# A change to a kernel

A Trainium2 kernel in raw Bass. Each change is traced through the code before it is run; then its result is given, and at the end why.

## The inputs

From the reference program:

~~~python
kernel_name = 'mk_flamingo_gated_d4_seqx_r8_309f21'
~~~

The reference program's inputs, by name, type and shape:

~~~text
x: float32 [2, 512, 128]
ctx_1024: float32 [2, 77, 128]
mask_Bx1xSxS2_if1: int32 [2, 1, 512, 77]
g_xattn: float32 [4]
g_ffn: float32 [4]
L0_xattn_w_sim: float32 [384]
L0_xattn_b_sim: float32 [1]
L0_xattn_W_qv: float32 [512, 128]
L0_xattn_b_qv: float32 [128]
L0_ffn_w1_shared: float32 [128, 512]
L0_ffn_w2_shared: float32 [512, 128]
L0_ffn_w1_routed: float32 [8, 128, 512]
L0_ffn_w2_routed: float32 [8, 512, 128]
L0_ffn_w_router: float32 [128, 8]
L1_xattn_Wq: float32 [128, 1024]
L1_xattn_Wk: float32 [128, 1024]
L1_xattn_Wv: float32 [128, 1024]
L1_xattn_Wo: float32 [1024, 128]
L1_ffn_w1: float32 [512, 128]
L1_ffn_b1: float32 [512]
L1_ffn_w2: float32 [128, 512]
L1_ffn_b2: float32 [128]
L2_xattn_Wq: float32 [128, 128]
L2_xattn_Wk: float32 [128, 128]
L2_xattn_Wv: float32 [128, 128]
L2_xattn_Wo: float32 [128, 128]
L2_xattn_bo: float32 [128]
L2_ffn_w_gate: float32 [512, 128]
L2_ffn_w_up: float32 [512, 128]
L2_ffn_w_down: float32 [128, 512]
L3_xattn_Wq: float32 [128, 128]
L3_xattn_bq: float32 [128]
L3_xattn_Wk: float32 [128, 128]
L3_xattn_bk: float32 [128]
L3_xattn_Wv: float32 [128, 128]
L3_xattn_bv: float32 [128]
L3_ffn_Wr: float32 [128, 8]
L3_ffn_br: float32 [8]
L3_ffn_W1: float32 [8, 128, 512]
L3_ffn_b1: float32 [8, 512]
L3_ffn_W2: float32 [8, 512, 128]
L3_ffn_b2: float32 [8, 128]
~~~

## The kernel

This version passes the check below. Parts that the changes do not touch are left out, as marked.

~~~python
from contextlib import ExitStack
import numpy as np
import concourse.bass as bass
from concourse import mybir
ALU = mybir.AluOpType
ACT = mybir.ActivationFunctionType
F32 = mybir.dt.float32
BF16 = mybir.dt.bfloat16
F32R = mybir.dt.float32r
I32 = mybir.dt.int32
U32 = mybir.dt.uint32
AX = mybir.AxisListType.X
RMAX = bass.bass_isa.ReduceOp.max
RADD = bass.bass_isa.ReduceOp.add
P = 128
B, SEQ, D = 2, 512, 128
TB = SEQ // P
T = B * TB
R = 77
E = 8
FF = 512
C = FF // P
H = 16
HR = H * R
CH = -(-HR // P)
HB = 512 // R
HEADS = [(h, min(h + HB, H)) for h in range(0, H, HB)]
DH1, DH2 = 64, D // H
# ... lines 29 to 42 stand in the diff
    def __init__(self, banks, full, free, keys):
        self.banks, self.full_sems, self.free_sems = banks, full, free
        self.use = {k: (i % len(banks), i // len(banks)) for i, k in enumerate(keys)}
        assert len(self.use) == len(keys)
    def bank(self, key):
        return self.banks[self.use[key][0]]
    def full(self, key):
        return self.full_sems[self.use[key][0]]
    def free(self, key):
        return self.free_sems[self.use[key][0]]
# ... lines 53 to 56 left out
    def filled(self, key):
        return self.full(key), self.use[key][1] + 1
    def freed(self, key):
        return self.free(key), self.use[key][1] + 1
def bank_keys():
    s = ["cb0"]
    o = []
# ... lines 64 to 78 stand in the diff
    s += [("sh", 0, c) for c in range(C)]
    t += [("v2", b, i) for b in range(B) for i in range(len(TCH))]
# ... lines 81 to 88 left out
    for layer in ("L1x", "L2x"):
# ... lines 90 to 108 left out
    t += [("lnT", "L3x", b) for b in range(B)]
    s += [("s3", b) for b in range(B)]
# ... lines 111 to 117 stand in the diff
    return s, t, o
def program(nc, a, out):
    ctx = ExitStack()
    with ctx:
        def sb(name, shape, dt=F32):
            return ctx.enter_context(nc.sbuf_tensor(name, shape, dt))
        def sem(name):
            return ctx.enter_context(nc.semaphore(name))
        x = sb("x", [P, T, D])
        ctx_rows = sb("ctx_rows", [R, B, D])
        ctxT = sb("ctxT", [P, B, R])
        gates = sb("gates", [P, 8])
        simw = sb("simw", [P, 3])
        b_sim = sb("b_sim", [1, 1])
        wqv0 = sb("wqv0", [P, 4, D])
# ... lines 133 to 137 left out
        wqT1 = sb("wqT1", [P, H * DH1 // P, D])
        wkv1 = sb("wkv1", [P, 2, H * DH1])
        wo1 = sb("wo1", [P, H * DH1 // P, D])
# ... lines 141 to 149 left out
        wr3 = sb("wr3", [P, E])
        br3 = sb("br3", [1, E])
        b1_3 = sb("b1_3", [P, E, C])
        ident = sb("ident", [P, P])
        identb = sb("identb", [P, P], BF16)
        ones = sb("ones", [P, P])
        iota8 = sb("iota8", [P, E])
        iotaj = sb("iotaj", [P, NB])
# ... lines 158 to 166 stand in the diff
        n1 = sb("n1", [P, B, CH, D])
# ... lines 168 to 171 left out
        m3 = sb("m3", [P, B * R])
        cb3 = sb("cb3_row", [1, B * R])
# ... lines 174 to 181 left out
        wsc = sb("wsc", [P, 20])
# ... lines 183 to 189 stand in the diff
        att_all = sb("att_all", [P, B * TB * (R + P)])
        att = att_all[:, 0:B * TB * R].rearrange("p (b t r) -> p b t r", b=B, t=TB)
        attT = att_all[0:R, B * TB * R:].rearrange("r (b n) -> r b n", b=B)
# ... lines 193 to 195 left out
        hqT, prodT = hq_prod[:, 0, :, :], hq_prod[:, 1, :, :]
        bat = sb("bat", [P, B, 12])
        wb0 = sb("wb0", [P, B, D])
# ... lines 199 to 210 left out
        pos = sb("pos", [P, K2, T], U32)
        eidf = sb("eidf", [P, NB])
        eid = sb("eid", [P, NB], U32)
        hT = sb("hT", [P, 2, C, TB * P])
        acc = sb("acc", [P, B, TB, D])
# ... lines 216 to 219 left out
        hmax = sb("hmax", [P, B * C + 2])
# ... lines 221 to 227 stand in the diff
        b1s = sb("b1s", [P, B, C])
        pr = sb("pr", [P, 3, HR])
# ... lines 230 to 235 left out
        guT = hqb[:, :, :].rearrange("p c n -> p (c n)").rearrange("p (t c k) -> p t c k", t=T, c=C)
# ... lines 237 to 242 stand in the diff
        w2s = acc[:, :, :, :].rearrange("p b t d -> p b (t d)")
# ... lines 244 to 257 stand in the diff
               hq_prod[:, :, :, :].rearrange("p w b n -> p (w b n)")[:, 0:HR]]
        b2_flat = m1[:, :, :].rearrange("p b n -> p (b n)")[0:1, 0:E * D]
# ... lines 260 to 265 left out
                        [sem(f"{name}{i}_free") for i in range(len(part))], keys)
# ... lines 267 to 275 stand in the diff
            return ld_sem[name], 16 * DMAS[name]
        const_ready = sem("const_ready")
        pool_step = sem("pool_step")
# ... lines 279 to 282 left out
        zero_ready = sem("zero_ready")
        xg_zero = sem("xg_zero")
        taken_ready = sem("taken_ready")
        pos_ready = sem("pos_ready")
        eid_ready = sem("eid_ready")
        scattered = sem("scattered")
# ... lines 289 to 300 stand in the diff
        bmax_ready = sem("bmax_ready")
# ... lines 302 to 308 stand in the diff
        p_exp = sem("p_exp")
# ... lines 310 to 322 left out
        x_final = sem("x_final")
# ... lines 324 to 329 stand in the diff
            if n % TB == TB - 1:
                return O.filled((layer, n // TB))
# ... lines 332 to 335 left out
        def _(sp):
            def ld(name, dst, src):
# ... lines 338 to 351 stand in the diff
            ld("l1x", wqT1[:, :, :], a["wqT1"])
            ld("l1x", wo1[:, :, :], a["wo1"])
# ... lines 354 to 357 left out
            ld("l3x", row_bv3[:, :], a["bv3"])
            ld("shared", experts[:, E, 0, :], a["w1_s"])
# ... lines 360 to 366 stand in the diff
            ld("l1f", b2_1[:, :], a["b2_1"].partition_broadcast(P))
            ld("l2f", fw_gu[:, :, :], a["fw_gu"])
# ... lines 369 to 372 left out
            def weights(j):
                if j >= NW:
                    sp.wait_ge(*O.filled(("dn", j - NW)))
                e = sp.value_load(eid[0:1, j:j + 1], min_val=0, max_val=E - 1)
                sp.dma_start(experts[:, j % NW, :, :].rearrange("p w n -> p (w n)"),
# ... lines 378 to 394 stand in the diff
            sp.wait_ge(*O.filled(("L1x", B - 1)))
            ld("l3f", b2_flat, a["b2_3"])
            outr = out.rearrange("b (t p) d -> p (b t) d", p=P)
            for b in range(B):
                sp.wait_ge(x_final, b + 1)
                sp.dma_start(outr[:, b * TB:b * TB + TB, :], x[:, b * TB:b * TB + TB, :]).then_inc(stored, 16)
            sp.wait_ge(stored, 16 * B)
        @block.gpsimd
# ... lines 403 to 422 stand in the diff
            pool.tensor_copy(identb[:, :], ident[:, :]).then_inc(const_ready, 1)
# ... lines 424 to 432 stand in the diff
            def add_bias(layer, bias, gate):
                first = (B + 1) * (layer == "L2x")
# ... lines 435 to 438 left out
                for b in range(B):
                    rows = x[:, b * TB:b * TB + TB, :]
# ... lines 441 to 443 left out
            def weight_totals():
                pool.wait_ge(wstat_ready, 1)
                pool.partition_all_reduce(wall[:, 0:2], wstat[:, 0:2], P, RMAX)
                pool.partition_all_reduce(wall[:, 2:5], wstat[:, 2:5], P, RADD).then_inc(wall_ready, 1)
            def normalise(layer):
                for n in range(T):
                    pool.wait_ge(p_recip, T * (layer == "L2x") + n + 1)
                    v = pr4[n % 4].rearrange("p (h r) -> p h r", h=H)
                    pool.tensor_tensor(v, v, psums[:, n % 4, 1, :].unsqueeze(2).to_broadcast([P, H, R]),
# ... lines 453 to 480 stand in the diff
                act.wait_ge(*ring_.filled(key))
                act.activation(dst, src, ACT.Copy).then_inc(ring_.free(key), 1)
            def copy_chunks(key, dst, c0, c1):
                bank = TR.bank(key)
                act.wait_ge(*TR.filled(key))
# ... lines 486 to 491 left out
                ins.then_inc(TR.free(key), 1)
            def transposed(layer, b):
                copy_out(TR, ("lnT", layer, b), lnTf[:, b * SEQ:b * SEQ + SEQ], TR.bank(("lnT", layer, b))[:, :])
# ... lines 495 to 500 stand in the diff
                for i in range(3):
# ... lines 502 to 507 left out
            for b in range(B):
                act.wait_ge(*S.freed(("sim", b)))
                act.activation(att[:, b, :, :], att[:, b, :, :], ACT.Exp).then_inc(att_exp, 1)
# ... lines 511 to 531 stand in the diff
            act.activation(k3T[:, :], S.bank("k3")[:, 0:B * R], ACT.Identity, bias=b3x[:, 1:2]).then_inc(S.free("k3"), 1)
# ... lines 533 to 566 left out
            def attention(layer, scale):
                base = T * (layer == "L2x")
# ... lines 569 to 623 left out
            for b in range(B):
                act.wait_ge(*S.freed(("s3", b)))
                act.activation(att[:, b, :, :], att[:, b, :, :], ACT.Exp, scale=D ** -0.5).then_inc(att_exp, 1)
# ... lines 627 to 633 stand in the diff
                    key = ("h3", b, c)
                    act.wait_ge(*S.filled(key))
                    act.activation(hT[:, b, c, :], S.bank(key)[:, :], ACT.Relu,
                                   bias=b1s[:, b, c:c + 1]).then_inc(S.free(key), 1)
        @block.tensor
        def _(pe):
            def acquire(ring_, key):
# ... lines 641 to 652 stand in the diff
                bank = acquire(TR, key)[:, :].bitcast(BF16)
                pe.wait_ge(xq_ready, B * (layer == "L2f") + b + 1)
                for t in range(TB):
                    ins = pe.transpose(bank[:, t * P:t * P + P], xqb[:, b * TB + t, :], identb[:, :])
                ins.then_inc(TR.full(key), 1)
# ... lines 658 to 679 left out
            pe.wait_ge(*S.freed("cb0"))
# ... lines 681 to 693 stand in the diff
                    for h in range(h0, h1):
                        p0, c = DH1 * (h // NK1), h % NK1
# ... lines 696 to 701 stand in the diff
                pe.matmul(bank[:, 0:1], ones[:, :], bat[:, b, 2:3], start=True, stop=True)
                for t in range(TB):
# ... lines 704 to 730 stand in the diff
                pe.wait_ge(*S.freed("k3"))
                pe.matmul(bank[:, 0:B * R], w3x[:, 0, :], k3T[:, :], start=True, stop=True)
                pe.matmul(bank[0:1, B * R:2 * B * R], b3x[:, 0:1], k3T[:, :], start=True, stop=True).then_inc(S.full("m3"), 1)
                bank = acquire(S, "v3")
                for b in range(B):
# ... lines 736 to 744 stand in the diff
                    ins = pe.matmul(bank[:, t * E:t * E + E], lnT[:, b * TB + t, :], w_router[:, :], start=True, stop=True)
# ... lines 746 to 751 stand in the diff
            pe.matmul(bank[:, 0:T * E], before[:, :], takenf, start=True, stop=False)
            for i in range(1, T):
                pe.matmul(bank[:, i * E:T * E], onesb[:, :], takenf[:, 0:(T - i) * E], start=False, stop=i == T - 1)
# ... lines 755 to 762 stand in the diff
            pe.matmul(bank[:, B * R:2 * B * R], w2x[:, 2, :], ctxTf, start=True, stop=True).then_inc(S.full("kv2"), 1)
            pe.wait_ge(*loaded("l3x"))
# ... lines 765 to 785 left out
            def group(g):
# ... lines 787 to 793 stand in the diff
                pe.wait_ge(*TR.freed(("xgT", j // 4)))
                pe.wait_ge(w_loaded[j % NW], 16 * (j // NW + 1))
# ... lines 796 to 943 left out
            for b in range(B):
                transpose_rows("L3x", b)
# ... lines 946 to 955 stand in the diff
                pe.wait_ge(att_ready, B + b + 1)
                for t in range(TB):
                    ins = pe.transpose(bank[0:R, t * P:t * P + P], att[:, b, t, :], ident[:, :])
                ins.then_inc(TR.full(("aT3", b)), 1)
            for b in range(B):
# ... lines 961 to 965 left out
                ins.then_inc(O.full(("L3x", b)), 1)
            for b in range(B):
# ... lines 968 to 982 stand in the diff
                    bank = acquire(S, ("h3", b, c))
                    pe.wait_ge(*lnT_done("L3f", b))
                    pe.matmul(bank[:, :], w1s[:, b, c * P:c * P + P], lnTf[:, b * SEQ:b * SEQ + SEQ],
                              start=True, stop=True).then_inc(S.full(("h3", b, c)), 1)
# ... lines 987 to 998 stand in the diff
            steps = [0]
            def step(ins):
# ... lines 1001 to 1023 stand in the diff
                rows = x[:, b * TB:b * TB + TB, :]
                dve.wait_ge(*O.filled(key))
                dve.scalar_tensor_tensor(rows, O.bank(key)[:, :].rearrange("p (t d) -> p t d", t=TB),
                                         G[:, gate:gate + 1], rows, ALU.mult, ALU.add).then_inc(O.free(key), 1)
# ... lines 1028 to 1035 left out
            dve.tensor_scalar(cb0[:, :], S.bank("cb0")[0:1, 0:B * R], b_sim[:, 0:1], None, ALU.add).then_inc(S.free("cb0"), 1)
# ... lines 1037 to 1067 left out
            for b in range(B):
# ... lines 1069 to 1074 stand in the diff
                                  ALU.mult).then_inc(S.free(("hc", b)), 1)
# ... lines 1076 to 1090 stand in the diff
                dve.wait_ge(*S.filled(key))
                dve.tensor_copy(logits[:, b * TB:b * TB + TB, :],
                                S.bank(key)[:, 0:TB * E].rearrange("p (t e) -> p t e", t=TB)).then_inc(S.free(key), 1)
                dve.wait_ge(*S.freed(key))
# ... lines 1095 to 1156 left out
            def add_shared(b):
                key = ("shy", b)
                rows = x[:, b * TB:b * TB + TB, :]
                dve.wait_ge(*O.filled(key))
                dve.scalar_tensor_tensor(rows, O.bank(key)[:, :].rearrange("p (t d) -> p t d", t=TB), G[:, 4:5], rows,
# ... lines 1162 to 1169 stand in the diff
                                                   ALU.mult, ALU.add)
# ... lines 1171 to 1186 left out
            def attention(layer, finish):
                base = T * (layer == "L2x")
# ... lines 1189 to 1221 left out
            for b in range(B):
                rows = ln[:, b * TB:b * TB + TB, :]
# ... lines 1224 to 1243 left out
            for b in range(B):
                key = ("L1f", b)
                q, rows = qtmp[:, b, :, :], x[:, b * TB:b * TB + TB, :]
# ... lines 1247 to 1306 left out
                softmax_out(b, B + b + 1)
# ... lines 1308 to 1321 stand in the diff
                e = dve.value_load(top3i[0:1, b, 0:1], min_val=0, max_val=E - 1)
                dve.tensor_copy(w1s[:, b, :], ex_flat[:, bass.ds(e * (2 * FF), FF)])
# ... lines 1324 to 1326 left out
            for b in range(B):
                rows, key = x[:, b * TB:b * TB + TB, :], ("L3f", b)
# ... lines 1329 to 1331 left out
def layout(i):
    def rows(w, n):
# ... lines 1334 to 1372 left out
~~~

## The check

Each version is built for the chip and then run in the instruction-level simulator with its race detector on. The run must end, and the outputs must be finite and agree with the reference within bounds. A version can fail by a data race, a semaphore race, a deadlock, NaN or inf, wrong values, a read of memory that it has not written, or a refusal by the build. The simulator fills memory that was never written with NaN and refuses most reads of bytes that still belong to an earlier tile.

## Change 1, to the kernel above

~~~diff
--- before.py
+++ after.py
@@ -29,14 +29,14 @@
 NK1 = H * DH1 // P
 K2 = 2
 NB = (SEQ * B * K2 + E * (P - 1)) // P
-NW = E
+NW = 5
+W = D + 4
 GRP = [(g, min(g + 4, NB)) for g in range(0, NB, 4)]
 HALVES = [(h, min(h + 3, half + H // 2)) for half in (0, H // 2) for h in range(half, half + H // 2, 3)]
 TCH = [(c, min(c + 4, CH)) for c in range(0, CH, 4)]
 EPS = 1e-5
 MAGIC = 1.5 * 2.0 ** 23
 MASKED = -(2.0 ** 100)
-GUESS = 1593268703.0
 QP = 127.0
 LAYERS = ["L0x", "L0f", "L1x", "L1f", "L2x", "L2f", "L3x", "L3f"]
 class Ring:
@@ -64,15 +64,18 @@
     t = [("lnT", "L0x", b) for b in range(B)]
     s += [("kv1", 0, i) for i in range(3)]
     s += [("sim", b) for b in range(B)]
-    s += [("hc", b) for b in range(B)]
+    s += ["cw1"]
     t += [("aT0", b) for b in range(B)]
     s += [("hq", b) for b in range(B)]
+    s += [("hc", b) for b in range(B)]
     o += [("L0x", b) for b in range(B)]
+    s += [("kv1", 1, i) for i in range(3)]
     t += [("lnT", "L0f", b) for b in range(B)]
-    s += [("router", b) for b in range(B)]
-    s += [("kv1", 1, i) for i in range(3)]
+    s += [("router", 0)]
+    s += [("m1", i) for i in range(len(HALVES) // 2)]
+    s += [("router", 1)]
     s += ["rank"]
-    s += [("m1", i) for i in range(len(HALVES))]
+    s += [("m1", i) for i in range(len(HALVES) // 2, len(HALVES))]
     s += [("n1T", i) for i in range(len(HALVES))]
     s += ["kv2", "k3", "m3", "v3"]
     t += [("n1", b, i) for b in range(B) for i in range(len(TCH))]
@@ -111,7 +114,6 @@
     t += [("aT3", b) for b in range(B)]
     o += [("L3x", b) for b in range(B)]
     t += [("lnT", "L3f", b) for b in range(B)]
-    s += [("mean", b) for b in range(B)]
     s += [("pick", b) for b in range(B)]
     s += [("h3", b, c) for b in range(B) for c in range(C)]
     o += [("L3f", b) for b in range(B)]
@@ -158,9 +160,9 @@
         before = sb("before", [P, P], BF16)
         onesb = sb("onesb", [P, P], BF16)
         headmask = sb("headmask", [P, H])
-        inv_seq = sb("inv_seq", [P, 1])
         magic = sb("magic", [P, 1])
         G = sb("G", [P, 8])
+        minus_half = sb("minus_half", [P, TB])
         m0 = sb("m0", [P, B, R])
         cb0 = sb("cb0_row", [1, B * R])
         m1 = sb("m1", [P, B, HR])
@@ -183,7 +185,7 @@
         bn = sb("bn", [P, T, 6])
         mv = sb("mv", [P, T, 2])
         rstd = sb("rstd", [P, T])
-        newton = sb("newton", [P, B, 3, TB])
+        var = sb("var", [P, B, TB])
         ln = sb("ln", [P, T, D])
         lnT = sb("lnT", [P, T, P])
         lnTf = lnT[:, :, :].rearrange("p t n -> p (t n)")
@@ -221,7 +223,7 @@
         hall = sb("hall", [P, 2])
         tsc = sb("tsc", [P, 8, T])
         gub = sb("gub", [P, 2, FF], BF16)
-        mean3 = sb("mean3", [P, B])
+        sum3 = sb("sum3", [P, B])
         sc3 = sb("sc3", [1, B, 8])
         top3 = sb("top3", [1, B, 8])
         top3i = sb("top3i", [1, B, 8], U32)
@@ -237,6 +239,7 @@
         qtmp = wqT1[:, :, :].rearrange("p (b t) d -> p b t d", b=B)
         b2s = wb0[0:1, :, :]
         mask = att_all[:, 0:B * TB * R].rearrange("p (n r) -> p n r", r=R).bitcast(I32)
+        cw1 = hqT[0:R, 0, 0:B * D].rearrange("r (b d) -> r b d", b=B)
         q2T = hqT
         o2T = hqT
         w1s = prodT
@@ -244,14 +247,17 @@
         ctxTf = ctxT[:, :, :].rearrange("p b r -> p (b r)")
         ex_flat = experts[:, :, :, :].rearrange("p e w n -> p (e w n)")
         b1_flat = b1_3[:, :, :].rearrange("p e c -> p (e c)")
-        xs = pr[:, :, :].rearrange("p n c -> p (n c)")[:, 0:NB * D].rearrange("p (j d) -> p j d", j=NB)
+        xs = ex_flat[:, NW * 2 * FF:NW * 2 * FF + NB * W].rearrange("p (j d) -> p j d", j=NB)
+        back = xs.bitcast(U32)
         prTf = prT[:, :, :, :].rearrange("p n c k -> p (n c k)")
         xgT = prTf[:, 0:2 * 4 * P].rearrange("p (g n) -> p g n", g=2)
         hb = prTf[:, 2 * 4 * P:2 * 4 * P + 3 * C * P].rearrange("p (n c k) -> p n c k", n=3, c=C)
         gy = ex_flat[:, 0:K2 * T * D].rearrange("p (k t d) -> p k t d", k=K2, t=T)
         ysb = acc[:, 0, :, :]
-        zero = acc[:, 1, 0, :]
-        past = acc[:, 1, 1:3, :].rearrange("p a d -> p (a d)")[:, 0:NB * E].rearrange("p (j e) -> p j e", j=NB)
+        lnk = prTf[:, 0:T * W].rearrange("p (t d) -> p t d", t=T)
+        lnk1 = prTf[:, T * W:2 * T * W].rearrange("p (t d) -> p t d", t=T)
+        zero = acc[:, 1, 0:2, :].rearrange("p a d -> p (a d)")[:, 0:W]
+        past = acc[:, 1, 2:4, :].rearrange("p a d -> p (a d)")[:, 0:NB * E].rearrange("p (j e) -> p j e", j=NB)
         nT = pr[:, 1:1 + B, :]
         pr4 = [pr[:, 0, :], pr[:, 1, :], pr[:, 2, :], att_all[:, 0:HR]]
         v2T = [wkv1[:, :, :].rearrange("p w n -> p (w n)")[:, 0:HR],
@@ -267,9 +273,9 @@
         S = ring("S", banks[0:4], s_keys)
         TR = ring("T", banks[4:6], t_keys)
         O = ring("O", banks[6:8], o_keys)
-        xg = nc.dram_tensor("xg", (NB * P, D), F32, kind="Internal").ap()
-        yg = nc.dram_tensor("yg", (NB * P, D), F32, kind="Internal").ap()
-        DMAS = {"x0": 1, "x1": 1, "ctx": 4, "gates": 2, "l0x": 3, "wk1": 1, "l1x": 3, "l2x": 2, "l3x": 3, "mask": 1,
+        xg = nc.dram_tensor("xg", (NB * P, W), F32, kind="Internal").ap()
+        yt = nc.dram_tensor("yt", (1 + K2 * T * P, D), F32, kind="Internal").ap()
+        DMAS = {"x0": 1, "x1": 1, "ctx": 3, "gates": 2, "l0x": 4, "wk1": 1, "l1x": 3, "l2x": 2, "l3x": 3, "mask": 1,
                 "l1f": 4, "l2f": 2, "l3f": 6, "shared": 2}
         ld_sem = {n: sem("loaded_" + n) for n in DMAS}
         def loaded(name):
@@ -289,12 +295,15 @@
         xs_loaded = [sem(f"xs{g}_loaded") for g in range(len(GRP))]
         w_loaded = [sem(f"w{i}_loaded") for i in range(NW)]
         y_stored = [sem(f"y{i}_stored") for i in range(4)]
-        gathered = [sem(f"gathered{t}") for t in range(T)]
+        y_back = [sem(f"y_back{b}") for b in range(B)]
+        rows_copied = sem("rows_copied")
         pen_ready = sem("pen_ready")
         wstat_ready = sem("wstat_ready")
         wall_ready = sem("wall_ready")
         wq_ready = sem("wq_ready")
         ln_ready = sem("ln_ready")
+        var_ready = sem("var_ready")
+        rstd_ready = sem("rstd_ready")
         xq_ready = sem("xq_ready")
         att_exp = sem("att_exp")
         att_ready = sem("att_ready")
@@ -302,7 +311,6 @@
         bmax_all = sem("bmax_all")
         bat_sub = sem("bat_sub")
         bat_exp = sem("bat_exp")
-        prod_ready = sem("prod_ready")
         wb0_ready = sem("wb0_ready")
         gap_ready = sem("gap_ready")
         gap_exp = sem("gap_exp")
@@ -324,6 +332,8 @@
         stored = sem("stored")
         def ln_done(layer, b):
             return ln_ready, 2 * LAYERS.index(layer) + b + 1
+        def var_done(layer, b):
+            return var_ready, 2 * LAYERS.index(layer) + b + 1
         def lnT_done(layer, b):
             return TR.freed(("lnT", layer, b))
         def pT_read(layer, n):
@@ -338,14 +348,10 @@
                 sp.dma_start(dst, src).then_inc(ld_sem[name], 16)
             xr = a["x"].rearrange("b (t p) d -> p (b t) d", p=P)
             ld("x0", x[:, 0:TB, :], xr[:, 0:TB, :])
-            ld("ctx", ctxT[:, :, :], a["ctxT"])
-            ld("ctx", simw[:, :], a["simw"])
             ld("x1", x[:, TB:T, :], xr[:, TB:T, :])
+            ld("l0x", wqv0[:, :, :], a["wqv0"])
             ld("wk1", wkv1[:, 0, :], a["wk1"])
             ld("mask", mask[:, :, :], a["mask"].rearrange("b (t p) r -> p (b t) r", p=P))
-            ld("ctx", ctx_rows[:, :, :], a["ctx_rows"])
-            ld("ctx", b_sim[:, :], a["b_sim"])
-            ld("l0x", wqv0[:, :, :], a["wqv0"])
             ld("l0x", bqv0[:, :], a["bqv0"].partition_broadcast(P))
             ld("l0x", w_router[:, :], a["w_router"])
             ld("l1x", wkv1[:, 1, :], a["wv1"])
@@ -360,7 +366,7 @@
             ld("shared", experts[:, E, 1, :], a["w2_s"])
             sp.wait_ge(zero_ready, 1)
             sp.dma_start(xg.rearrange("(j p) d -> p j d", p=P),
-                         zero.unsqueeze(1).to_broadcast([P, NB, D])).then_inc(xg_zero, 16)
+                         zero.unsqueeze(1).to_broadcast([P, NB, W])).then_inc(xg_zero, 16)
             ld("l1f", fw1[:, :], a["fw1"])
             ld("l1f", fw2[:, :, :], a["fw2"])
             ld("l1f", fb1[:, :], a["fb1"])
@@ -378,17 +384,23 @@
                              a["w12_0"][bass.ds(e * P, P), :]).then_inc(w_loaded[j % NW], 16)
             sp.wait_ge(eid_ready, 1)
             for j in range(NW):
+                if j > 0:
+                    sp.wait_ge(scattered, 16 * 3 * j)
                 weights(j)
             sp.wait_ge(scattered, 16 * K2 * T)
-            sp.wait_ge(*TR.filled(("n1", B - 1, len(TCH) - 1)))
             for g, (j0, j1) in enumerate(GRP):
                 sp.dma_start(xs[:, j0:j1, :],
                              xg[j0 * P:j1 * P, :].rearrange("(j p) d -> p j d", p=P)).then_inc(xs_loaded[g], 16)
-            for j in range(NB):
-                if j + NW < NB:
-                    weights(j + NW)
-                sp.wait_ge(*O.freed(("dn", j)))
-                sp.dma_start(yg[j * P:j * P + P, :], ysb[:, j % 4, :]).then_inc(y_stored[j % 4], 16)
+            for j in range(NW, NB):
+                weights(j)
+            sp.wait_ge(*O.filled(("dn", NB - 1)))
+            for i in range(4):
+                sp.wait_ge(y_stored[i], 16 * len(range(i, NB, 4)))
+            for b in range(B):
+                for k in range(K2):
+                    r = 1 + k * T * P + b * SEQ
+                    sp.dma_start(gy[:, k, b * TB:b * TB + TB, :],
+                                 yt[r:r + SEQ, :].rearrange("(t p) d -> p t d", p=P)).then_inc(y_back[b], 16)
             sp.wait_ge(*ln_done("L1x", B - 1))
             ld("l3f", experts[:, 0:E, 0, :], a["w1_3"])
             ld("l3f", experts[:, 0:E, 1, :], a["w2_3"])
@@ -403,20 +415,23 @@
         def _(pool):
             pool.dma_start(gates[:, 0:4], a["g_xattn"].partition_broadcast(P)).then_inc(ld_sem["gates"], 16)
             pool.dma_start(gates[:, 4:8], a["g_ffn"].partition_broadcast(P)).then_inc(ld_sem["gates"], 16)
+            pool.memset(minus_half[:, :], -0.5).then_inc(pool_step, 1)
             pool.memset(ident[:, :], 0.0).then_inc(pool_step, 1)
             pool.memset(headmask[:, :], 1.0).then_inc(pool_step, 1)
             pool.memset(ones[:, :], 1.0)
-            pool.memset(inv_seq[:, :], 1.0 / SEQ)
             pool.memset(magic[:, :], MAGIC)
             pool.iota(iota8[:, :], pattern=[[1, E]], base=0, channel_multiplier=0,
                       allow_small_or_imprecise_dtypes=True).then_inc(const_ready, 1)
             pool.memset(zero, 0.0).then_inc(zero_ready, 1)
-            pool.wait_ge(pool_step, 2)
+            for k, rows in enumerate((lnk, lnk1)):
+                pool.iota(rows[:, :, D:W].bitcast(I32), pattern=[[P, T], [0, W - D]], base=1 + k * T * P,
+                          channel_multiplier=1)
+            pool.wait_ge(pool_step, 3)
             pool.affine_select(out=ident[:, :], in_=ident[:, :], compare_op=ALU.not_equal, fill=1.0,
                                base=0, pattern=[[-1, P]], channel_multiplier=1).then_inc(const_ready, 1)
             pool.affine_select(out=headmask[:, :], in_=headmask[:, :], compare_op=ALU.is_ge, fill=0.0,
                                base=0, pattern=[[-DH2, H]], channel_multiplier=1).then_inc(pool_step, 1)
-            pool.wait_ge(pool_step, 3)
+            pool.wait_ge(pool_step, 4)
             pool.affine_select(out=headmask[:, :], in_=headmask[:, :], compare_op=ALU.is_ge, fill=0.0,
                                base=DH2 - 1, pattern=[[DH2, H]], channel_multiplier=-1).then_inc(const_ready, 1)
             pool.wait_ge(const_ready, 2)
@@ -424,9 +439,15 @@
             pool.iota(iotaj[:, :], pattern=[[1, NB]], base=0, channel_multiplier=0,
                       allow_small_or_imprecise_dtypes=True).then_inc(const_ready, 1)
             pool.memset(onesb[:, :], 1.0).then_inc(pool_step, 1)
-            pool.wait_ge(pool_step, 4)
+            pool.wait_ge(pool_step, 5)
             pool.affine_select(out=before[:, :], in_=onesb[:, :], compare_op=ALU.is_ge, fill=0.0,
                                base=-1, pattern=[[1, P]], channel_multiplier=-1).then_inc(const_ready, 1)
+            def inverse_root(layer):
+                for b in range(B):
+                    pool.wait_ge(*var_done(layer, b))
+                    pool.tensor_tensor(rstd[:, b * TB:b * TB + TB], var[:, b, :], minus_half[:, :],
+                                       ALU.pow).then_inc(rstd_ready, 1)
+            inverse_root("L0x")
             for b in range(B):
                 pool.wait_ge(bmax_ready, b + 1)
                 pool.partition_all_reduce(bat[:, b, 1:2], bat[:, b, 0:1], P, RMAX).then_inc(bmax_all, 1)
@@ -453,28 +474,35 @@
                                        ALU.mult).then_inc(p_ready, 1)
             pool.wait_ge(*loaded("l0x"))
             add_bias("L0x", bqv0, 0)
+            inverse_root("L0f")
             pool.wait_ge(xg_zero, 16)
             pool.wait_ge(pos_ready, 1)
+            pool.wait_ge(rows_copied, B)
             for t in range(T):
-                for k in range(K2):
+                for k, rows in enumerate((lnk, lnk1)):
                     pool.indirect_dma_start(out=xg, out_offset=bass.IndirectOffsetOnAxis(ap=pos[:, k, t:t + 1], axis=0),
-                                            in_=ln[:, t, :], in_offset=None).then_inc(scattered, 16)
-            weight_totals()
-            for i in range(4):
-                pool.wait_ge(y_stored[i], 16 * len(range(i, NB, 4)))
-            for t in range(T):
-                for k in range(K2):
-                    pool.indirect_dma_start(out=gy[:, k, t, :], out_offset=None, in_=yg,
-                                            in_offset=bass.IndirectOffsetOnAxis(ap=pos[:, k, t:t + 1], axis=0)
-                                            ).then_inc(gathered[t], 16)
+                                            in_=rows[:, t, :], in_offset=None).then_inc(scattered, 16)
+            for j in range(NB):
+                if j % 4 == 0:
+                    pool.wait_ge(xs_loaded[j // 4], 16)
+                pool.wait_ge(*O.freed(("dn", j)))
+                pool.indirect_dma_start(out=yt, out_offset=bass.IndirectOffsetOnAxis(ap=back[:, j, D:D + 1], axis=0),
+                                        in_=ysb[:, j % 4, :], in_offset=None).then_inc(y_stored[j % 4], 16)
+                if j == 6:
+                    weight_totals()
+            inverse_root("L1x")
             normalise("L1x")
+            inverse_root("L1f")
             for i in range(2):
                 pool.wait_ge(amax_ready, i + 1)
                 pool.partition_all_reduce(hall[:, i:i + 1], hmax[:, B * C + i:B * C + i + 1], P,
                                           RMAX).then_inc(amax_all, 1)
             pool.wait_ge(*loaded("l2x"))
+            inverse_root("L2x")
             add_bias("L2x", bo2, 2)
             normalise("L2x")
+            for layer in ("L2f", "L3x", "L3f"):
+                inverse_root(layer)
         @block.scalar
         def _(act):
             def copy_out(ring_, key, dst, src):
@@ -495,6 +523,9 @@
             def quantised(layer, b):
                 copy_out(TR, ("xqT", layer, b), xqT[:, b * SEQ:b * SEQ + SEQ],
                          TR.bank(("xqT", layer, b))[:, :].bitcast(BF16)[:, 0:SEQ])
+            for name, dst, src in (("ctx", ctxT[:, :, :], a["ctxT"]), ("ctx", simw[:, :], a["simw"]),
+                                   ("ctx", b_sim[:, :], a["b_sim"]), ("l0x", ctx_rows[:, :, :], a["ctx_rows"])):
+                act.dma_start(dst, src).then_inc(ld_sem[name], 16)
             act.wait_ge(*loaded("gates"))
             act.activation(G[:, :], gates[:, :], ACT.Tanh).then_inc(gates_ready, 1)
             def keys_values_1(w):
@@ -511,21 +542,28 @@
                 act.wait_ge(bat_sub, b + 1)
                 act.activation(bat[:, b, 8:12], bat[:, b, 8:12], ACT.Exp,
                                accum_out=bat[:, b, 2:3]).then_inc(bat_exp, 1)
-            def copy_heads(name, dst):
-                for i, (h0, h1) in enumerate(HALVES):
+            def copy_heads(name, dst, first, last):
+                for i in range(first, last):
+                    h0, h1 = HALVES[i]
                     copy_out(S, (name, i), dst[:, :, h0 * R:h1 * R].rearrange("p b (h r) -> p h b r", r=R),
                              S.bank((name, i))[:, 0:(h1 - h0) * B * R].rearrange("p (h b r) -> p h b r", b=B, r=R))
+            copy_out(S, "cw1", cw1[:, :, :], S.bank("cw1")[0:R, 0:B * D].rearrange("r (b d) -> r b d", b=B))
             for b in range(B):
                 copy_out(TR, ("aT0", b), attT[:, b, :], TR.bank(("aT0", b))[0:R, :])
-            for b in range(B):
-                copy_out(S, ("hq", b), hqT[:, b, :], S.bank(("hq", b))[:, :])
-            for b in range(B):
-                transposed("L0f", b)
+            def rows_again(b):
+                act.wait_ge(*ln_done("L0f", b))
+                act.activation(lnk1[:, b * TB:b * TB + TB, 0:D], lnk[:, b * TB:b * TB + TB, 0:D],
+                               ACT.Copy).then_inc(rows_copied, 1)
             keys_values_1(1)
+            transposed("L0f", 0)
+            rows_again(0)
+            copy_heads("m1", m1, 0, len(HALVES) // 2)
+            transposed("L0f", 1)
+            rows_again(1)
             act.wait_ge(gap_ready, 1)
             act.activation(tw[:, 1, :], tw[:, 0, :], ACT.Exp).then_inc(gap_exp, 1)
-            copy_heads("m1", m1)
-            copy_heads("n1T", nT)
+            copy_heads("m1", m1, len(HALVES) // 2, len(HALVES))
+            copy_heads("n1T", nT, 0, len(HALVES))
             copy_out(S, "kv2", kv2T[:, :, :], S.bank("kv2")[:, 0:2 * B * R].rearrange("p (w r) -> p w r", w=2))
             act.wait_ge(*loaded("l3x"))
             act.wait_ge(*S.filled("k3"))
@@ -627,7 +665,10 @@
             for b in range(B):
                 copy_out(TR, ("aT3", b), attT[:, b, :], TR.bank(("aT3", b))[0:R, :])
             for b in range(B):
-                transposed("L3f", b)
+                key = ("lnT", "L3f", b)
+                act.wait_ge(*TR.filled(key))
+                act.activation(lnTf[:, b * SEQ:b * SEQ + SEQ], TR.bank(key)[:, :], ACT.Copy,
+                               accum_out=sum3[:, b:b + 1]).then_inc(TR.free(key), 1)
             for b in range(B):
                 act.wait_ge(pick_ready, b + 1)
                 for c in range(C):
@@ -641,12 +682,12 @@
                 if ring_.reused(key):
                     pe.wait_ge(*ring_.freed_before(key))
                 return ring_.bank(key)
-            def transpose_rows(layer, b):
+            def transpose_rows(layer, b, rows=ln):
                 key = ("lnT", layer, b)
                 bank = acquire(TR, key)
                 pe.wait_ge(*ln_done(layer, b))
                 for t in range(TB):
-                    ins = pe.transpose(bank[:, t * P:t * P + P], ln[:, b * TB + t, :], ident[:, :])
+                    ins = pe.transpose(bank[:, t * P:t * P + P], rows[:, b * TB + t, 0:D], ident[:, :])
                 ins.then_inc(TR.full(key), 1)
             def transpose_quantised(layer, b):
                 key = ("xqT", layer, b)
@@ -681,13 +722,15 @@
             for b in range(B):
                 bank = acquire(S, ("sim", b))
                 pe.wait_ge(*lnT_done("L0x", b))
-                for t in range(TB):
-                    o = bank[:, t * R:t * R + R]
-                    pe.matmul(o, lnT[:, b * TB + t, :], m0[:, b, :], start=True, stop=False)
-                    ins = pe.matmul(o, ones[0:1, :], cb0[:, b * R:b * R + R], start=False, stop=True)
+                pe.matmul(bank[:, 0:TB * R].rearrange("p (t r) -> p t r", t=TB), ones[0:1, :],
+                          cb0[:, b * R:b * R + R].unsqueeze(1).to_broadcast([1, TB, R]), start=True, stop=False)
+                for t in range(TB):
+                    ins = pe.matmul(bank[:, t * R:t * R + R], lnT[:, b * TB + t, :], m0[:, b, :],
+                                    start=False, stop=t == TB - 1)
                 ins.then_inc(S.full(("sim", b)), 1)
-            def per_head(name, w, weight):
-                for i, (h0, h1) in enumerate(HALVES):
+            def per_head(name, w, weight, first, last):
+                for i in range(first, last):
+                    h0, h1 = HALVES[i]
                     key = (name, i)
                     bank = acquire(S, key)
                     pe.wait_ge(*S.freed(("kv1", w, 2)))
@@ -696,6 +739,21 @@
                         ins = pe.matmul(bank[:, (h - h0) * B * R:(h - h0 + 1) * B * R], weight[p0:p0 + DH1, c, :],
                                         kv1T[p0:p0 + DH1, w, c, :], start=True, stop=True)
                     ins.then_inc(S.full(key), 1)
+            pe.wait_ge(*loaded("l0x"))
+            bank = acquire(S, "cw1")
+            for b in range(B):
+                ins = pe.matmul(bank[0:R, b * D:b * D + D], ctxT[:, b, :], wqv0[:, 1, :], start=True, stop=True)
+            ins.then_inc(S.full("cw1"), 1)
+            for b in range(B):
+                bank = acquire(TR, ("aT0", b))
+                pe.wait_ge(att_ready, b + 1)
+                for t in range(TB):
+                    ins = pe.transpose(bank[0:R, t * P:t * P + P], att[:, b, t, :], ident[:, :])
+                ins.then_inc(TR.full(("aT0", b)), 1)
+            for b in range(B):
+                bank = acquire(S, ("hq", b))
+                pe.wait_ge(*TR.freed(("aT0", b)))
+                pe.matmul(bank[:, :], ctx_rows[:, b, :], attT[:, b, :], start=True, stop=True).then_inc(S.full(("hq", b)), 1)
             for b in range(B):
                 bank = acquire(S, ("hc", b))
                 pe.wait_ge(bat_exp, b + 1)
@@ -704,27 +762,19 @@
                     ins = pe.matmul(bank[:, 1:2], ln[:, b * TB + t, :], bat[:, b, 8 + t:9 + t],
                                     start=(t == 0), stop=(t == TB - 1))
                 ins.then_inc(S.full(("hc", b)), 1)
-            for b in range(B):
-                bank = acquire(TR, ("aT0", b))
-                pe.wait_ge(att_ready, b + 1)
-                for t in range(TB):
-                    ins = pe.transpose(bank[0:R, t * P:t * P + P], att[:, b, t, :], ident[:, :])
-                ins.then_inc(TR.full(("aT0", b)), 1)
-            for b in range(B):
-                bank = acquire(S, ("hq", b))
-                pe.wait_ge(*TR.freed(("aT0", b)))
-                pe.matmul(bank[:, :], ctx_rows[:, b, :], attT[:, b, :], start=True, stop=True).then_inc(S.full(("hq", b)), 1)
-            pe.wait_ge(*loaded("l0x"))
+            pe.wait_ge(*S.freed("cw1"))
             for b in range(B):
                 bank = acquire(O, ("L0x", b))
+                for t in range(TB):
+                    pe.matmul(bank[:, t * D:t * D + D], attT[:, b, t * P:t * P + P], cw1[:, b, :],
+                              start=(t == 0), stop=False)
                 pe.wait_ge(wb0_ready, b + 1)
+                for t in range(TB):
+                    pe.matmul(bank[:, t * D:t * D + D], lnT[:, b * TB + t, :], wb0[:, b, :], start=False, stop=False)
                 pe.wait_ge(*S.freed(("hq", b)))
-                pe.wait_ge(prod_ready, b + 1)
-                for t in range(TB):
-                    o = bank[:, t * D:t * D + D]
-                    pe.matmul(o, lnT[:, b * TB + t, :], wb0[:, b, :], start=True, stop=False)
-                    pe.matmul(o, hqT[:, b, t * P:t * P + P], wqv0[:, 1, :], start=False, stop=False)
-                    ins = pe.matmul(o, prodT[:, b, t * P:t * P + P], wqv0[:, 2, :], start=False, stop=True)
+                for t in range(TB):
+                    ins = pe.matmul(bank[:, t * D:t * D + D], prodT[:, b, t * P:t * P + P], wqv0[:, 2, :],
+                                    start=False, stop=t == TB - 1)
                 ins.then_inc(O.full(("L0x", b)), 1)
             def m3_and_v3():
                 bank = acquire(S, "m3")
@@ -736,9 +786,7 @@
                     pe.matmul(bank[0:R, b * D:b * D + D], ctxT[:, b, :], w3x[:, 2, :], start=True, stop=False)
                     ins = pe.matmul(bank[0:R, b * D:b * D + D], ones[0:1, 0:R], row_bv3[:, :], start=False, stop=True)
                 ins.then_inc(S.full("v3"), 1)
-            for b in range(B):
-                transpose_rows("L0f", b)
-            for b in range(B):
+            def router(b):
                 bank = acquire(S, ("router", b))
                 pe.wait_ge(*lnT_done("L0f", b))
                 for t in range(TB):
@@ -746,6 +794,11 @@
                 ins.then_inc(S.full(("router", b)), 1)
             pe.wait_ge(*loaded("l1x"))
             keys_values_1(1)
+            transpose_rows("L0f", 0, lnk)
+            router(0)
+            per_head("m1", 0, wqT1, 0, len(HALVES) // 2)
+            transpose_rows("L0f", 1, lnk)
+            router(1)
             bank = acquire(S, "rank")
             takenf = taken[:, :, :].rearrange("p t e -> p (t e)")
             pe.wait_ge(taken_ready, 1)
@@ -755,8 +808,8 @@
             for t in range(T):
                 ins = pe.matmul(bank[:, T * E:T * E + E], onesb[:, :], taken[:, t, :], start=(t == 0), stop=(t == T - 1))
             ins.then_inc(S.full("rank"), 1)
-            per_head("m1", 0, wqT1)
-            per_head("n1T", 1, wo1)
+            per_head("m1", 0, wqT1, len(HALVES) // 2, len(HALVES))
+            per_head("n1T", 1, wo1, 0, len(HALVES))
             pe.wait_ge(*loaded("l2x"))
             bank = acquire(S, "kv2")
             pe.matmul(bank[:, 0:B * R], w2x[:, 1, :], ctxTf, start=True, stop=True)
@@ -787,7 +840,7 @@
                 bank = acquire(TR, ("xgT", g))
                 pe.wait_ge(xs_loaded[g], 16)
                 for j in range(*GRP[g]):
-                    ins = pe.transpose(bank[:, (j % 4) * P:(j % 4 + 1) * P], xs[:, j, :], ident[:, :])
+                    ins = pe.transpose(bank[:, (j % 4) * P:(j % 4 + 1) * P], xs[:, j, 0:D], ident[:, :])
                 ins.then_inc(TR.full(("xgT", g)), 1)
             def block_up(j):
                 bank = acquire(S, ("bu", j))
@@ -946,10 +999,11 @@
             for b in range(B):
                 bank = acquire(S, ("s3", b))
                 pe.wait_ge(*lnT_done("L3x", b))
-                for t in range(TB):
-                    o = bank[:, t * R:t * R + R]
-                    pe.matmul(o, lnT[:, b * TB + t, :], m3[:, b * R:b * R + R], start=True, stop=False)
-                    ins = pe.matmul(o, ones[0:1, :], cb3[:, b * R:b * R + R], start=False, stop=True)
+                pe.matmul(bank[:, 0:TB * R].rearrange("p (t r) -> p t r", t=TB), ones[0:1, :],
+                          cb3[:, b * R:b * R + R].unsqueeze(1).to_broadcast([1, TB, R]), start=True, stop=False)
+                for t in range(TB):
+                    ins = pe.matmul(bank[:, t * R:t * R + R], lnT[:, b * TB + t, :], m3[:, b * R:b * R + R],
+                                    start=False, stop=t == TB - 1)
                 ins.then_inc(S.full(("s3", b)), 1)
             for b in range(B):
                 bank = acquire(TR, ("aT3", b))
@@ -968,15 +1022,9 @@
                 transpose_rows("L3f", b)
             pe.wait_ge(*loaded("l3f"))
             for b in range(B):
-                bank = acquire(S, ("mean", b))
-                for t in range(TB):
-                    ins = pe.matmul(bank[:, 0:1], ln[:, b * TB + t, :], inv_seq[:, :],
-                                    start=(t == 0), stop=(t == TB - 1))
-                ins.then_inc(S.full(("mean", b)), 1)
-            for b in range(B):
                 bank = acquire(S, ("pick", b))
-                pe.wait_ge(*S.freed(("mean", b)))
-                pe.matmul(bank[0:1, 0:E], mean3[:, b:b + 1], wr3[:, :], start=True, stop=True).then_inc(S.full(("pick", b)), 1)
+                pe.wait_ge(*lnT_done("L3f", b))
+                pe.matmul(bank[0:1, 0:E], sum3[:, b:b + 1], wr3[:, :], start=True, stop=True).then_inc(S.full(("pick", b)), 1)
             for b in range(B):
                 pe.wait_ge(pick_ready, b + 1)
                 for c in range(C):
@@ -987,12 +1035,12 @@
             for b in range(B):
                 bank = acquire(O, ("L3f", b))
                 pe.wait_ge(*S.freed(("h3", b, C - 1)))
-                for t in range(TB):
-                    o = bank[:, t * D:t * D + D]
+                pe.matmul(bank[:, :].rearrange("p (t d) -> p t d", t=TB), ones[0:1, :],
+                          b2s[:, b, :].unsqueeze(1).to_broadcast([1, TB, D]), start=True, stop=False)
+                for t in range(TB):
                     for c in range(C):
-                        pe.matmul(o, hT[:, b, c, t * P:t * P + P], w2s[:, b, c * P:c * P + P],
-                                  start=(c == 0), stop=False)
-                    ins = pe.matmul(o, ones[0:1, :], b2s[:, b, :], start=False, stop=True)
+                        ins = pe.matmul(bank[:, t * D:t * D + D], hT[:, b, c, t * P:t * P + P], w2s[:, b, c * P:c * P + P],
+                                        start=False, stop=t == TB - 1 and c == C - 1)
                 ins.then_inc(O.full(("L3f", b)), 1)
         @block.vector
         def _(dve):
@@ -1001,23 +1049,17 @@
                 steps[0] += 1
                 ins.then_inc(dve_step, 1)
                 dve.wait_ge(dve_step, steps[0])
-            def normalise(layer, b, ready=True):
+            def normalise(layer, b, out=ln):
                 for t in range(b * TB, b * TB + TB):
                     ins = dve.bn_stats(bn[:, t, :], x[:, t, :])
                 step(ins)
                 for t in range(b * TB, b * TB + TB):
                     ins = dve.bn_aggr(mv[:, t, :], bn[:, t, :])
                 step(ins)
-                y, sq = rstd[:, b * TB:b * TB + TB], newton[:, b, 2, :]
-                dve.tensor_scalar(newton[:, b, 1, :], mv[:, b * TB:b * TB + TB, 1], EPS, -0.5, ALU.add, ALU.mult)
-                step(dve.tensor_scalar(newton[:, b, 0, :], mv[:, b * TB:b * TB + TB, 1], EPS, 0.5, ALU.add, ALU.mult))
-                step(dve.tensor_scalar(y.bitcast(I32), newton[:, b, 0, :].bitcast(I32), -0.5, GUESS, ALU.mult, ALU.add))
-                for _ in range(3):
-                    step(dve.tensor_tensor(sq, y, y, ALU.mult))
-                    step(dve.tensor_tensor(sq, sq, newton[:, b, 1, :], ALU.mult))
-                    step(dve.scalar_tensor_tensor(y, sq, 1.5, y, ALU.add, ALU.mult))
+                dve.tensor_scalar(var[:, b, :], mv[:, b * TB:b * TB + TB, 1], EPS, None, ALU.add).then_inc(var_ready, 1)
+                dve.wait_ge(rstd_ready, var_done(layer, b)[1])
                 for t in range(b * TB, b * TB + TB):
-                    ins = dve.tensor_scalar(ln[:, t, :], x[:, t, :], mv[:, t, 0:1], rstd[:, t:t + 1],
+                    ins = dve.tensor_scalar(out[:, t, 0:D], x[:, t, :], mv[:, t, 0:1], rstd[:, t:t + 1],
                                             ALU.subtract, ALU.mult)
                 ins.then_inc(ln_ready, 1)
             def update(key, b, gate, src=None):
@@ -1069,6 +1111,11 @@
                 softmax_out(b, b + 1)
             dve.wait_ge(*loaded("l0x"))
             for b in range(B):
+                key = ("hq", b)
+                dve.wait_ge(*S.filled(key))
+                dve.tensor_tensor(prodT[:, b, :], S.bank(key)[:, :], lnTf[:, b * SEQ:b * SEQ + SEQ],
+                                  ALU.mult).then_inc(S.free(key), 1)
+            for b in range(B):
                 dve.wait_ge(*S.filled(("hc", b)))
                 step(dve.reciprocal(bat[:, b, 3:4], S.bank(("hc", b))[:, 0:1]))
                 dve.tensor_scalar(bat[:, b, 4:5], S.bank(("hc", b))[:, 1:2], bat[:, b, 3:4], None,
@@ -1076,15 +1123,11 @@
                 dve.wait_ge(*S.freed(("hc", b)))
                 dve.scalar_tensor_tensor(wb0[:, b, :], wqv0[:, 3, :], bat[:, b, 4:5], wqv0[:, 0, :], ALU.mult,
                                          ALU.add).then_inc(wb0_ready, 1)
-            for b in range(B):
-                dve.wait_ge(*S.freed(("hq", b)))
-                dve.tensor_tensor(prodT[:, b, :], hqT[:, b, :], lnTf[:, b * SEQ:b * SEQ + SEQ],
-                                  ALU.mult).then_inc(prod_ready, 1)
             dve.wait_ge(gates_ready, 1)
             for b in range(B):
                 dve.wait_ge(biased, b + 2)
                 update(("L0x", b), b, 0)
-                normalise("L0f", b)
+                normalise("L0f", b, lnk)
             dve.wait_ge(const_ready, 6)
             for b in range(B):
                 key = ("router", b)
@@ -1162,8 +1205,8 @@
                                          ALU.mult, ALU.add).then_inc(O.free(key), 1)
                 dve.wait_ge(*O.freed(key))
             def combine(b):
+                dve.wait_ge(y_back[b], 16 * K2)
                 for t in range(b * TB, b * TB + TB):
-                    dve.wait_ge(gathered[t], 16 * K2)
                     step(dve.scalar_tensor_tensor(x[:, t, :], gy[:, 0, t, :], pw[:, 0, t:t + 1], x[:, t, :],
                                                   ALU.mult, ALU.add))
                     ins = dve.scalar_tensor_tensor(x[:, t, :], gy[:, 1, t, :], pw[:, 1, t:t + 1], x[:, t, :],
@@ -1308,14 +1351,12 @@
             for b in range(B):
                 update(("L3x", b), b, 3)
                 normalise("L3f", b)
-            for b in range(B):
-                dve.wait_ge(*S.filled(("mean", b)))
-                dve.tensor_copy(mean3[:, b:b + 1], S.bank(("mean", b))[:, 0:1]).then_inc(S.free(("mean", b)), 1)
             dve.wait_ge(*loaded("l3f"))
             for b in range(B):
                 key = ("pick", b)
                 dve.wait_ge(*S.filled(key))
-                dve.tensor_tensor(sc3[:, b, :], S.bank(key)[0:1, 0:E], br3[:, :], ALU.add).then_inc(S.free(key), 1)
+                dve.scalar_tensor_tensor(sc3[:, b, :], S.bank(key)[0:1, 0:E], 1.0 / SEQ, br3[:, :], ALU.mult,
+                                         ALU.add).then_inc(S.free(key), 1)
                 dve.wait_ge(*S.freed(key))
                 step(dve.max(top3[:, b, :], sc3[:, b, :]))
                 step(dve.max_index(top3i[:, b, :], top3[:, b, :], sc3[:, b, :]))
~~~

### Trace

1. Hunks in order.
 - Constants: `NW` 8 to 5, `W` = 132, `GUESS` gone.
 - Ring keys: S gains `cw1`; `hc`, `kv1 1`, `router` and `m1` move; `mean` goes.
 - Buffers: `inv_seq`, `newton` and `mean3` out; `minus_half`, `var` and `sum3` in. Aliases `cw1`, `xs`, `back`, `lnk`, `lnk1`, `zero`, `past`.
 - DRAM and counts: `xg` gets W columns, `yt` replaces `yg`; `ctx` 3, `l0x` 4.
 - Semaphores: `y_back`, `rows_copied`, `var_ready`, `rstd_ready` in; `gathered`, `prod_ready` out.
 - SP: paced weight loads, no y stores, final `gy` loads. Pool: iota indices, `inverse_root`, scatter of y, `weight_totals` at j = 6.
 - ACT: four loads, `cw1`, `rows_again`, split `copy_heads`, L3f accumulator.
 - PE: bias-first sums, `cw1`, new order. DVE: variance handoff, `prodT` from PSUM, `combine`, scaled `pick`.

2. Sizes. NB = (2048 + 1016) // 128 = 23. `xs` starts at 5·1024 = 5120 and takes 23·132 = 3036, ending at 8156. The shared expert `experts[:, E, ...]` starts at 8192, so it is not touched. `lnk` is 0:1056 and `lnk1` 1056:2112 of `prTf`, within the 2560 that `hb` already reaches. `zero` uses 132 of 256; `past` uses 184 of 256 in a disjoint part.

3. Can weights overwrite `xs`? They use slot j % 5, ending at 5120. Slot reuse at j = 5 waits `O.filled(("dn", 0))`, and j = 22 waits dn 17. `gy` covers 0:2048 and is loaded only after dn 22 is filled and all four `y_stored` totals arrive. The later `l3f` load waits `ln_done("L1x", B - 1)`, after `combine` has read `gy`. This closes.

4. Load counts. `ctx`: ctxT, simw, b_sim = 3. `l0x`: wqv0, bqv0, w_router on SP plus ctx_rows on ACT = 4. PE waits `loaded("l0x")` before both `cw1` and `hq`.

5. Pool constants. `pool_step` runs minus_half, ident, headmask = 3, then wait 3; headmask select 4; onesb 5; wait 5. The two index iotas carry no increment. Does anything prove them finished before the scatter DMA? The later ident select raises `const_ready`, on which Pool waits at 2. The Trainium skill says GpSimd is strict FIFO per core, and completion needs all eight cores, so each core's earlier iota work is behind it.

6. Token indices. Iota gives 1 + 1024k + 128t + p, matching `r = 1 + k * T * P + b * SEQ`. Largest is 2048, with `yt` holding 2049 rows. Padding rows of `xg` are zero, so their index is 0, a row that no load reads. All rows 1 to 2048 get one writer.

7. Row 0 gets several writers: duplicates inside one scatter and from scatters j and j+1, both possibly in flight, since only reuse of `ysb` after four separates them. The Trainium skill says a repeated plain scatter row keeps one writer's data. That value is unused, so results are safe; whether the detector objects to this dump row is an open risk. `yt[r:...]` begins at row 1, so no reader meets it.

8. `lnk` writers: DVE writes 0:128, iota writes 128:132. ACT copies 0:128 into `lnk1` after `ln_done`. Pool waits `rows_copied` at 2, which covers both copies. `xgT` and `hb` overwrite the region only after `xs_loaded`, itself behind `scattered` 256. No early overwrite.

9. Paced waits: `sp.wait_ge(scattered, 16 * 3 * j)` at 48, 96, 144, 192 while Pool issues 16 DMAs back to back. Can different DMAs meet 48? On hardware yes, as engines finish independently. Does a byte depend on it? Weights go to slots 1 to 4, which no scatter touches; the true dependency waits 256, the total. It therefore only delays. A strict semaphore detector could still object; this is the weightiest doubt. No cycle: the scatters need `xg_zero`, `pos_ready` and `rows_copied`, none of which needs slots 1 to 4.

10. S order. With sim0 at position a: cw1 a+2, hq0 a+3, hq1 a+4, hc a+5 and a+6, kv1 a+7 to a+9, router0 a+10, m1 0–2 a+11 to a+13, router1 a+14, rank a+15. PE acquires in exactly that order. HALVES has six entries, three on each side. router1 reuses router0's bank, freed by DVE after both L0f normalisations. ACT copies in matching order: kv1, lnT 0, m1 0–2, lnT 1. No cycle in the printed lines.

11. L0x sum. `cw1` is ctx·W of shape [77, 128], and attT.T @ cw1 equals the former hq.T @ W. `start=(t == 0)` clears the bank's bits; t = 1 to 3 write clear columns, hence overwrite; later terms add. `prodT` is ordered by `S.freed(("hq", b))`, whose increment rides on the DVE multiply. `cw1` lives in the `hqT` half, `prodT` in the other.

12. Bias-first sums in sim, s3 and L3f. One matmul writes 308 or 512 columns, within a bank, with start; the rest add. `b2s` is read behind the same `h3` freed wait as before. DVE's `hq` multiply has one PSUM and one SBUF input, which is legal.

13. Variance handoff. Both sides use 2·index + b + 1, and Pool serves layers in order. L0x comes before the bmax waits; L0f after `add_bias`; L1x after 23 scatters, as DVE needs `y_back` first; L1f before the amax waits; L2x before its bias. The `var` rewrite follows the `rstd_ready` wait. `(var + EPS) ** -0.5` is the wanted value. The Trainium skill does not say whether GpSimd accepts `ALU.pow`.

14. `weight_totals` at j = 6 waits `wstat_ready`; the lines that raise it and that wait `wall_ready` are left out, so no cycle can be shown. The `ysb` writer is left out as well.

15. L3f: `sum3` is the sum over 512 tokens per feature, since the transpose has features on partitions. Its increment on `TR.free` is awaited by PE, and 1/SEQ is applied in `pick`. Removal of `mean` is matched in keys, PE and DVE.

16. Weighing: no printed line yields a wrong value, missing write or cycle. The riskiest new access is the scatter through `back` into `yt`; `xs_loaded`, `O.freed` and the four `y_stored` totals before the reload close its useful rows. Remaining doubts are the partial `scattered` waits, then row 0, then `pow` on Pool. A pass is the likelier forecast, with a semaphore race the main alternative.

Verdict before the run: it passes the check (chance of passing: 62 in 100).

### Result

The version failed with a semaphore race.

~~~text
SemaphoreRace: SP (I-99) waits for semaphore $141 scattered >= 48, which can be met by Pool (I-548) (incremented it to 16), Pool (I-551) (incremented it to 32), Pool (I-554) (incremented it to 48) and also by Pool (I-587) (incremented it to 224), Pool (I-590) (incremented it to 240), Pool (I-593) (incremented it to 256): on hardware the wait may pass after either.
~~~

## Trying a fix

Step 9 found it: SP's (I-99) wait for `scattered` >= 48 counts Pool's I-548, I-551 and I-554, yet the unordered I-587, I-590 and I-593 (224 to 256) can also meet it. Waiting for the total, 256, leaves none uncounted and still holds slots 1 to 4 back.

~~~diff
--- before.py
+++ after.py
@@ -386,5 +386,5 @@
             for j in range(NW):
                 if j > 0:
-                    sp.wait_ge(scattered, 16 * 3 * j)
+                    sp.wait_ge(scattered, 16 * K2 * T)
                 weights(j)
             sp.wait_ge(scattered, 16 * K2 * T)
~~~

All 16 scatters add 256, so every SP wait on `scattered` now counts every increment. The same repair covers the waits at 96, 144 and 192. The scatters need none of weight slots 1 to 4, so no cycle arises. The run now reaches code that the race hid: the repeated writes to row 0 of `yt` and `weight_totals` at j = 6. Row 0 weighs most. Chance of passing: 75 in 100.

The patched version failed with a data race.

~~~text
RaceCondition: Single-core race (core 0)
WRITE(yt) without proper synchronization with prior op WRITE(yt) that updates y2_stored to 16, but this WRITE only waited on y2_stored >= 0. Both are SDMA packets (numbered per (queue, engine) ring, over the whole run, in the order their producers registered them): prior is packets on SWDGE queue 0 (qPoolDynamic) engines 0,1,2,3,4,5,6,7,8,9,10,11,12,13,14,15 (#20 on engine 0); current is packets on SWDGE queue 0 (qPoolDynamic) engines 11,12,13,14,15 (#22 on engine 0): the two DMAs spray these bytes over their engines differently (or the simulator does not know which engine moves which byte of  [cut]
[cut]
~~~

### A second try, on top of the first

The first fault is gone; one that it hid shows, step 7's open risk. The prior WRITE(yt) takes `y_stored[2]` to 16, so it is scatter j = 2. The current one is a later Pool scatter that waited for that semaphore only to 0, likely j = 4, if each DMA adds one packet number from #20 to #22. Padding rows carry index 0, so both write row 0 of `yt`. Change 1 brought in that row. Its loop waits only `xs_loaded` and `O.freed`, and nothing orders two DMAs over engines. The message is cut after the engine remark. Every scatter must follow the previous one's completion. A wait for scatter j - 1 before scatter j chains all 23, and no index changes. Waiting for j - 4 alone would leave neighbours unordered.

~~~diff
--- before.py
+++ after.py
@@ -487,4 +487,6 @@
                     pool.wait_ge(xs_loaded[j // 4], 16)
                 pool.wait_ge(*O.freed(("dn", j)))
+                if j > 0:
+                    pool.wait_ge(y_stored[(j - 1) % 4], 16 * ((j - 1) // 4 + 1))
                 pool.indirect_dma_start(out=yt, out_offset=bass.IndirectOffsetOnAxis(ap=back[:, j, D:D + 1], axis=0),
                                         in_=ysb[:, j % 4, :], in_offset=None).then_inc(y_stored[j % 4], 16)
~~~

For j = 4 the wait is `y_stored[3]` at 16, for j = 5 `y_stored[0]` at 32. Each wait counts every increment issued so far on its semaphore, and the next one follows it in Pool's order. Scatter j - 1 is already issued, so no cycle arises. Repeated zeros inside one scatter remain; the run raised nothing on them. `ALU.pow` ran before this point. `weight_totals` and the later layers are the main risk. Chance of passing: 77 in 100.

The patched version passed the check.

The pass confirms both repairs together for the build and the simulator; the patched version was not run on a chip. They add more order than needed: all 23 scatters are chained, though only padding rows collide, which gives up their overlap, and slots 1 to 4 lose their staged pacing. "Every scatter must follow" is too strong, since distinct padding rows would also do. "Its loop waits only" omits `wstat_ready` at j = 6. Row 0 still repeats inside one scatter.

## Why change 1 failed

When several DMAs in flight raise a semaphore, an increment that a wait does not count is safe only when it is ordered after the wait or after the increments that the wait counted. The check lists a semaphore race as a failure of its own. Before the change SP waited only for the total, `16 * K2 * T`, which no partial set can reach.

The second fault is a write after a write. By the Trainium skill's DMA page, two DMAs are ordered by the first one's completion semaphore, not by their queue or engines. The check asks for that order even on a row that nobody reads. Before the change SP stored each block to its own rows, `yg[j * P:j * P + P, :]`, so no two stores met.

A chip would not be harmed by the first fault: the partial waits only pace weight loads into slots 1 to 4, which no scatter reads or writes, and the loads of `xs` still stood behind 256. Nor would the second fault harm it, if the bytes are those of row 0: the loads of `gy` begin at row 1. Not run on a chip.

The trace in hindsight. Step 9 reached the place and left it as a doubt. It asked "Does a byte depend on it?" and answered "It therefore only delays." The assumption was that a semaphore race needs harmed data. Unguarded increments on one semaphore and a threshold below their total settled the verdict before the run. Step 16 then ranked this certain breach as a mere doubt under a pass.

Step 7 left row 0 of `yt` open, because its value is unused. The same assumption was at work: the second run failed on writes to `yt` that nothing ordered, which fits that row. The patched version keeps the shared row and passes with the scatters chained, so repeats inside one scatter were not refused here. It also keeps `ALU.pow` on Pool, so step 13's doubt is closed for the build and simulator only.

To carry over. When a change adds a wait on a semaphore that several DMAs in flight raise, look at each increment that the threshold does not count: one that is ordered neither after the wait nor after the increments it counted fails this check, even if the wait only paces work and protects no bytes. Likewise, order two DMAs that write one row, even a row that nobody reads.
